# A change to a kernel

A Trainium2 kernel in raw Bass. Each change is traced through the code before it is run; then its result is given, and at the end why.

## The inputs

From the reference program:

~~~python
kernel_name = 'mk_conv_seq_d1_conv_nchw512_a3f8e4'
_drawn_inputs = setup_inputs
def setup_inputs(seed: int = 0):
    np.random.seed(seed)
    _w = jnp.asarray
    def _rec_inputs():
        import jax
        import jax.numpy as jnp
        _gk = jax.random.key(seed)
        x = -9.26e-05 + 0.9999 * jax.random.normal(jax.random.fold_in(_gk, 1), (8, 512, 96, 96), jnp.float32)
        return x
    x = _rec_inputs()
    def _L0_conv_setup():
        import jax, jax.numpy as jnp
        import numpy as np
        NEG_INF = -jnp.inf
        key = jax.random.key(seed)
        ks = jax.random.split(key, 8)
        B, C, H, W = (8, 512, 96, 96)
        IC = max(1, C // 8)
        s = 1.0 / np.sqrt(C)
        x = jax.random.normal(ks[0], (B, C, H, W), dtype=jnp.float32)
        Wq = jax.random.normal(ks[1], (IC, C), dtype=jnp.float32) * s
        bq = jax.random.normal(ks[2], (IC,), dtype=jnp.float32) * s
        Wk = jax.random.normal(ks[3], (IC, C), dtype=jnp.float32) * s
        bk = jax.random.normal(ks[4], (IC,), dtype=jnp.float32) * s
        Wv = jax.random.normal(ks[5], (C, C), dtype=jnp.float32) * s
        bv = jax.random.normal(ks[6], (C,), dtype=jnp.float32) * s
        gamma = jnp.full((1,), 0.5, dtype=jnp.float32)
        return {'x': x, 'Wq': Wq, 'bq': bq, 'Wk': Wk, 'bk': bk, 'Wv': Wv, 'bv': bv, 'gamma': gamma}
    _L0_conv_all = _L0_conv_setup()
    _L0_conv_in = {k: v for k, v in _L0_conv_all.items() if k in ('Wq', 'bq', 'Wk', 'bk', 'Wv', 'bv', 'gamma', )}
    del _L0_conv_all
    return {
        "x": x,
        "L0_conv_Wq": _L0_conv_in["Wq"],
        "L0_conv_bq": _L0_conv_in["bq"],
        "L0_conv_Wk": _L0_conv_in["Wk"],
        "L0_conv_bk": _L0_conv_in["bk"],
        "L0_conv_Wv": _L0_conv_in["Wv"],
        "L0_conv_bv": _L0_conv_in["bv"],
        "L0_conv_gamma": _L0_conv_in["gamma"],
    }
def setup_inputs(seed=0):
    import zlib
    import numpy as np
    out = dict(_drawn_inputs(seed))
    spreads = {}
    factors = {'L0_conv_bk': 8.0, 'L0_conv_bv': 2.693}
    for name, (base, spread) in spreads.items():
        noise = np.random.default_rng([zlib.crc32(name.encode()), seed]).standard_normal(out[name].shape)
        drawn = base * np.exp(spread * noise) if base else spread * noise
        out[name] = jnp.asarray(drawn.astype(out[name].dtype))
    for name, factor in factors.items():
        out[name] = (out[name] * factor).astype(out[name].dtype)
    return out
~~~

## The kernel

This version passes the check below.

~~~python
from contextlib import ExitStack
import numpy as np
import concourse.bass as bass
from concourse import mybir
F32 = mybir.dt.float32
F32R = mybir.dt.float32r
ALU = mybir.AluOpType
ACT = mybir.ActivationFunctionType
AX_X = mybir.AxisListType.X
P = 128
MASKED = -3.0e38
BANK = 512
def build_program(nc, x, wkq_t, bias_kq, wv_t, bv, gamma, ident, diag, out):
    B, C, H, W = x.shape
    kq_kept_out = nc.dram_tensor("keys_queries", (B, P, H * W), F32).ap()
    values = nc.dram_tensor("values", (B, C // P, H * W, P), F32).ap()
    cross_attention(nc, x, wkq_t, bias_kq, wv_t, bv, gamma, ident, diag, kq_kept_out, values, out)
def cross_attention(nc, x, wkq_t, bias_kq, wv_t, bv_d, gamma_d, ident_d, diag_d, keys_queries, values, out):
    B, C, H, W = x.shape
    KT = C // P
    CT = C // P
    IC = wkq_t.shape[1] // 2
    BP = 2 * P
    NB = H * W // BP
    R = 4
    RW = R * W
    NG = H // R
    CH = 2 * R
    NCH = H // CH
    NU = H // R
    UNITS = CT * 2 * NU
    SLOTS = 6
    AHEAD = SLOTS - 1
    EXP_FIRST, EXP_LAST = 1, 7
    NORM_FIRST = 9
    PASS_FIRST = 12
    PER_CT = (NB - PASS_FIRST) // CT
    GAP = 2 * NU // PER_CT
    HELD = NB - PER_CT
    YR = 2 * R
    NY = H // YR
    KQ_PIECES = 10
    assert H == W and NB * BP == H * W and UNITS % SLOTS == 0 and PASS_FIRST + PER_CT * CT == NB
    assert 4 * RW <= 3 * R * P and CT % 2 == 0 and NCH == 12 and NG % 2 == 0 and HELD % KQ_PIECES == 0
    with ExitStack() as ctx:
        def sb(name, shape, dt=F32):
            return ctx.enter_context(nc.sbuf_tensor(name, shape, dt))
        def sem(name):
            return ctx.enter_context(nc.semaphore(name))
        e_row = sb("e_row", [W, H, W])
        e_col = sb("e_col", [H, W, H])
        sums_of = [sb(f"sums{p}", [P, H, W]) for p in range(2)]
        w_hi = sb("w_hi", [P, KT, C], F32R)
        w_lo = sb("w_lo", [P, KT, C], F32R)
        kq_hi = sb("kq_hi", [P, KT, 2 * IC], F32R)
        kq_lo = sb("kq_lo", [P, KT, 2 * IC], F32R)
        x_in = [sb(f"x_in{p}", [P, KT, BP]) for p in range(2)]
        x_hi = [sb(f"x_hi{p}", [P, KT, BP], F32R) for p in range(2)]
        x_lo = [sb(f"x_lo{p}", [P, KT, BP], F32R) for p in range(2)]
        kq_out = sb("kq_out", [2 * IC, BP])
        v_out = [sb(f"v_out{t}", [P, C]) for t in range(2)]
        ring = sb("ring", [P, SLOTS, R, P])
        max_row = sb("max_row", [W, H])
        max_col = sb("max_col", [H, W])
        sum_row = sb("sum_row", [W, H])
        sum_col = sb("sum_col", [H, W])
        ident = sb("ident", [P, P])
        diag = sb("diag", [H, H])
        bkq = sb("bkq", [P, 1])
        bv = sb("bv", [P, CT])
        gamma = sb("gamma", [P, 1])
        gamma_bv = sb("gamma_bv", [P, CT])
        stage = ring[:, :, :, :].rearrange("p s r c -> p (s r c)")
        def k_rows(p):
            return stage[:, p * RW:(p + 1) * RW]
        def k_cols(p):
            return stage[:, (2 + p) * RW:(3 + p) * RW]
        def sum_of(b, ct):
            return sums_of[(b + ct) % 2]
        def kq_of(b):
            return sums_of[(b + 1) % 2]
        def flat(t):
            return t[:, :, :].rearrange("p h w -> p (h w)")
        raw = flat(sum_of(0, 0))
        wv_raw = raw[:, 0:KT * C].rearrange("p (t o) -> p t o", t=KT)
        wkq_raw = raw[:, KT * C:KT * (C + 2 * IC)].rearrange("p (t o) -> p t o", t=KT)
        ps = ctx.enter_context(nc.psum_tensor("ps", [P, 8, BANK], F32))
        V_BANK, KQ_BANK, ROW_BANK, COL_BANK = 0, 2, 4, 6
        params_in = sem("params_in")
        wv_scaled = sem("wv_scaled")
        hi_split = sem("hi_split")
        lo_split = sem("lo_split")
        bias_scaled = sem("bias_scaled")
        x_loaded = [sem(f"x_loaded{p}") for p in range(2)]
        x_hi_done = sem("x_hi_done")
        x_lo_done = sem("x_lo_done")
        v_mm = [sem(f"v_mm{t}") for t in range(2)]
        v_kept = [sem(f"v_kept{t}") for t in range(2)]
        v_stored = [sem(f"v_stored{t}") for t in range(2)]
        kq_mm = sem("kq_mm")
        kq_kept = sem("kq_kept")
        kq_stored = sem("kq_stored")
        kq_loaded = sem("kq_loaded")
        zeros_laid = sem("zeros_laid")
        k_rows_laid = sem("k_rows_laid")
        k_cols_laid = sem("k_cols_laid")
        e_row_mm = sem("e_row_mm")
        e_col_mm = sem("e_col_mm")
        e_row_kept = sem("e_row_kept")
        e_col_kept = sem("e_col_kept")
        max_done = sem("max_done")
        stat_turned = sem("stat_turned")
        joint_done = sem("joint_done")
        shifted = sem("shifted")
        exp_done = sem("exp_done")
        sum_done = sem("sum_done")
        total_done = sem("total_done")
        inv_done = sem("inv_done")
        scaled_row = sem("scaled_row")
        scaled_col = sem("scaled_col")
        p_row_turned = [sem(f"p_row_turned{p}") for p in range(2)]
        p_col_turned = [sem(f"p_col_turned{p}") for p in range(2)]
        p_row_kept = [sem(f"p_row_kept{p}") for p in range(2)]
        p_col_kept = [sem(f"p_col_kept{p}") for p in range(2)]
        v_in = [sem(f"v_in{s}") for s in range(SLOTS)]
        att_mm = sem("att_mm")
        att_kept = sem("att_kept")
        y_loaded = [sem(f"y_loaded{p}") for p in range(2)]
        out_stored = [sem(f"out_stored{r}") for r in range(NY)]
        def chunk_of(e, c):
            return e[:, c * CH:(c + 1) * CH, :]
        def blocks_before(ct, rows, u):
            i, rest = divmod(rows * NU + u - GAP // 2, GAP)
            return [PASS_FIRST + ct * PER_CT + i] if rest == 0 else []
        def held(n):
            b, i = divmod(n, NB)
            return max(b - 1, 0) * HELD + (min(i + 1, HELD) if b else 0)
        block_ = ctx.enter_context(nc.Block())
        @block_.sync
        def _(sp):
            def load_x(n):
                b, i = divmod(n, NB)
                if b == B:
                    return
                if n >= 2:
                    sp.wait_ge(x_hi_done, n - 1)
                    sp.wait_ge(x_lo_done, n - 1)
                sp.dma_start(x_in[n % 2][:, :, :],
                             x[b].rearrange("(t p) h w -> p t (h w)", p=P)[:, :, i * BP:(i + 1) * BP]
                             ).then_inc(x_loaded[n % 2], 16)
            def store_values(n):
                b, i = divmod(n, NB)
                for t in range(2):
                    sp.wait_ge(v_kept[t], n + 1)
                    sp.dma_start(values[b].rearrange("t n c -> n t c")[i * BP + t * P:i * BP + (t + 1) * P, :, :],
                                 v_out[t][:, :].rearrange("p (t c) -> p t c", t=CT)).then_inc(v_stored[t], 16)
            def store_kq(n):
                b, i = divmod(n, NB)
                if b and i < HELD:
                    sp.wait_ge(kq_kept, n + 1)
                    sp.dma_start(keys_queries[b, :, i * BP:(i + 1) * BP], kq_out[:, :]).then_inc(kq_stored, 16)
            def landed(b, ct, r):
                sp.wait_ge(out_stored[r], (b * CT + ct + 1) * 16)
            def load_kq(b, j):
                if j == 0:
                    for r in range(NY):
                        landed(b - 1, CT - 2, r)
                    sp.wait_ge(kq_stored, b * HELD * 16)
                some = slice(j * (HELD // KQ_PIECES) * BP, (j + 1) * (HELD // KQ_PIECES) * BP)
                sp.dma_start(flat(kq_of(b))[:, some], keys_queries[b, :, some]).then_inc(kq_loaded, 16)
            def load_y(b, ct, r):
                sp.dma_start(sum_of(b, ct)[:, r * YR:(r + 1) * YR, :],
                             x[b, ct * P:(ct + 1) * P, r * YR:(r + 1) * YR, :]
                             ).then_inc(y_loaded[(b + ct) % 2], 16)
            def store_y(b, ct, r):
                sp.wait_ge(att_kept, b * UNITS + ct * 2 * NU + NU + (r + 1) * (YR // R))
                sp.dma_start(out[b, ct * P:(ct + 1) * P, r * YR:(r + 1) * YR, :],
                             sum_of(b, ct)[:, r * YR:(r + 1) * YR, :]).then_inc(out_stored[r], 16)
            sp.dma_start(wv_raw, wv_t.rearrange("(t p) o -> p t o", p=P)).then_inc(params_in, 16)
            sp.dma_start(wkq_raw, wkq_t.rearrange("(t p) o -> p t o", p=P)).then_inc(params_in, 16)
            sp.dma_start(gamma[:, :], gamma_d).then_inc(params_in, 16)
            sp.dma_start(bkq[:, :], bias_kq).then_inc(params_in, 16)
            sp.dma_start(bv[:, :], bv_d).then_inc(params_in, 16)
            sp.dma_start(ident[:, :], ident_d).then_inc(params_in, 16)
            sp.dma_start(diag[:, :], diag_d).then_inc(params_in, 16)
            load_x(0)
            load_x(1)
            for n in range(NB):
                load_x(n + 2)
                store_values(n)
                if n == 2:
                    sp.wait_ge(lo_split, 2)
                    for r in range(NY):
                        load_y(0, 0, r)
            for b in range(B):
                more = b + 1 < B
                next_n = (b + 1) * NB
                def block(i):
                    if more:
                        load_x(next_n + i + 2)
                        store_values(next_n + i)
                        store_kq(next_n + i)
                if b:
                    for r in range(NY):
                        landed(b - 1, CT - 1, r)
                        load_y(b, 0, r)
                block(0)
                sp.wait_ge(e_row_mm, (b + 1) * NG)
                sp.wait_ge(e_col_mm, (b + 1) * NG)
                for r in range(NY):
                    load_y(b, 1, r)
                for i in range(1, PASS_FIRST):
                    block(i)
                for k in range(UNITS):
                    ct, u = divmod(k, 2 * NU)
                    rows, u = divmod(u, NU)
                    began = blocks_before(ct, rows, u) if more else []
                    for i in began:
                        load_x(next_n + i + 2)
                    r, rest = divmod(u, YR // R)
                    if rest == 0 and rows and r:
                        store_y(b, ct, r - 1)
                    if rest == 0 and not rows and ct and r == 0:
                        store_y(b, ct - 1, NY - 1)
                    if rest == 1 and not rows and 0 < ct < CT - 1:
                        landed(b, ct - 1, r)
                        load_y(b, ct + 1, r)
                    if rest == 1 and not rows and more and ct == CT - 1 and 0 < r <= KQ_PIECES:
                        load_kq(b + 1, r - 1)
                    for i in began:
                        store_values(next_n + i)
                        store_kq(next_n + i)
                store_y(b, CT - 1, NY - 1)
            for r in range(NY):
                landed(B - 1, CT - 1, r)
            for t in range(2):
                sp.wait_ge(v_stored[t], B * NB * 16)
        @block_.tensor
        def _(pe):
            pe.wait_ge(params_in, 7 * 16)
            pe.wait_ge(hi_split, 2)
            pe.wait_ge(lo_split, 2)
            def block(n):
                p = n % 2
                pe.wait_ge(x_hi_done, n + 1)
                pe.wait_ge(x_lo_done, n + 1)
                for t in range(2):
                    at = slice(t * P, (t + 1) * P)
                    pe.wait_ge(v_kept[t], n)
                    i = 0
                    for k in range(KT):
                        for v, w in ((x_hi, w_hi), (x_hi, w_lo), (x_lo, w_hi)):
                            mm = nc.tensor.matmul(ps[:, V_BANK + t, 0:C], v[p][:, k, at], w[:, k, :],
                                                  start=(i == 0), stop=(i == 3 * KT - 1))
                            i += 1
                    mm.then_inc(v_mm[t], 1)
                pe.wait_ge(kq_kept, max(n - 1, 0))
                i = 0
                for k in range(KT):
                    for w, v in ((kq_hi, x_hi), (kq_hi, x_lo), (kq_lo, x_hi)):
                        mm = nc.tensor.matmul(ps[:, KQ_BANK + p, 0:BP], w[:, k, :], v[p][:, k, :],
                                              start=(i == 0), stop=(i == 3 * KT - 1))
                        i += 1
                mm.then_inc(kq_mm, 1)
            def energies(b):
                pe.wait_ge(att_kept, b * UNITS)
                pe.wait_ge(kq_kept, (b + 1) * NB)
                if b:
                    pe.wait_ge(kq_loaded, b * KQ_PIECES * 16)
                kq = kq_of(b)
                for g in range(NG):
                    p, at = g % 2, b * NG + g
                    pe.wait_ge(k_rows_laid, at + 1)
                    pe.wait_ge(e_row_kept, max(at - 1, 0))
                    for r in range(R):
                        mm = nc.tensor.matmul(ps[0:W, ROW_BANK + p, r * W:(r + 1) * W], kq[:, g * R + r, :],
                                              k_rows(p)[:, r * W:(r + 1) * W], start=True, stop=True)
                    mm.then_inc(e_row_mm, 1)
                    pe.wait_ge(k_cols_laid, at + 1)
                    pe.wait_ge(e_col_kept, max(at - 1, 0))
                    for r in range(R):
                        mm = nc.tensor.matmul(ps[0:H, COL_BANK + p, r * H:(r + 1) * H], kq[:, :, g * R + r],
                                              k_cols(p)[:, r * H:(r + 1) * H], start=True, stop=True)
                    mm.then_inc(e_col_mm, 1)
            def turn_stats(row, col):
                nc.tensor.transpose(ps[0:H, ROW_BANK, 0:W], row[:, :], ident[0:W, 0:W]).then_inc(stat_turned, 1)
                nc.tensor.transpose(ps[0:W, COL_BANK, 0:H], col[:, :], ident[0:H, 0:H]).then_inc(stat_turned, 1)
            def turn_probs(b, c):
                at = b * NCH + c
                pe.wait_ge(scaled_row, at + 1)
                for p in range(2):
                    pe.wait_ge(p_row_kept[p], at)
                    for r in range(R):
                        mm = nc.tensor.transpose(ps[0:W, ROW_BANK + p, r * W:(r + 1) * W],
                                                 e_row[:, c * CH + p * R + r, :], ident[0:W, 0:W])
                    mm.then_inc(p_row_turned[p], 1)
                pe.wait_ge(scaled_col, at + 1)
                for p in range(2):
                    pe.wait_ge(p_col_kept[p], at)
                    for r in range(R):
                        mm = nc.tensor.transpose(ps[0:H, COL_BANK + p, r * H:(r + 1) * H],
                                                 e_col[:, c * CH + p * R + r, :], ident[0:H, 0:H])
                    mm.then_inc(p_col_turned[p], 1)
            def attend(m, rows, u):
                s, bank = m % SLOTS, ROW_BANK + m % 4
                a = e_row if rows else e_col
                pe.wait_ge(v_in[s], (m // SLOTS + 1) * 16)
                pe.wait_ge(att_kept, max(m - 3, 0))
                for r in range(R):
                    mm = nc.tensor.matmul(ps[:, bank, r * W:(r + 1) * W], ring[0:H, s, r, :],
                                          a[:, u * R + r, :], start=True, stop=True)
                mm.then_inc(att_mm, 1)
            for n in range(NB):
                block(n)
            for b in range(B):
                def beside(i):
                    if b + 1 < B:
                        block((b + 1) * NB + i)
                energies(b)
                beside(0)
                pe.wait_ge(max_done, (b + 1) * NG * 2)
                turn_stats(max_row, max_col)
                for i in range(EXP_FIRST, EXP_LAST + 1):
                    beside(i)
                pe.wait_ge(sum_done, (b + 1) * NCH * 2)
                turn_stats(sum_row, sum_col)
                beside(EXP_LAST + 1)
                for c in range(NCH):
                    turn_probs(b, c)
                    if c % 4 == 3:
                        beside(NORM_FIRST + c // 4)
                for p in range(2):
                    pe.wait_ge(p_row_kept[p], (b + 1) * NCH)
                    pe.wait_ge(p_col_kept[p], (b + 1) * NCH)
                for k in range(UNITS):
                    ct, u = divmod(k, 2 * NU)
                    rows, u = divmod(u, NU)
                    for i in blocks_before(ct, rows, u):
                        beside(i)
                    attend(b * UNITS + k, rows, u)
        @block_.scalar
        def _(act):
            act.wait_ge(params_in, 7 * 16)
            nc.scalar.activation(kq_hi[:, :, :], wkq_raw, ACT.Copy).then_inc(hi_split, 1)
            act.wait_ge(wv_scaled, 1)
            nc.scalar.activation(w_hi[:, :, :], wv_raw, ACT.Copy).then_inc(hi_split, 1)
            def split(n):
                p = n % 2
                act.wait_ge(x_loaded[p], (n // 2 + 1) * 16)
                act.wait_ge(v_mm[1], max(n - 1, 0))
                act.wait_ge(kq_mm, max(n - 1, 0))
                nc.scalar.activation(x_hi[p][:, :, :], x_in[p][:, :, :], ACT.Copy).then_inc(x_hi_done, 1)
            def block(n):
                b, i = divmod(n, NB)
                if n + 1 < B * NB:
                    split(n + 1)
                act.wait_ge(v_mm[0], n + 1)
                act.wait_ge(v_stored[0], n * 16)
                nc.scalar.activation(v_out[0][:, :], ps[:, V_BANK, 0:C], ACT.Copy).then_inc(v_kept[0], 1)
                act.wait_ge(kq_mm, n + 1)
                if b and i < HELD:
                    kq = kq_out[:, :]
                    act.wait_ge(kq_stored, held(n - 1) * 16)
                else:
                    kq = flat(kq_of(b))[:, i * BP:(i + 1) * BP]
                    if b and i == HELD:
                        for r in range(NY):
                            act.wait_ge(out_stored[r], ((b - 1) * CT + CT - 1) * 16)
                nc.scalar.activation(kq, ps[:, KQ_BANK + n % 2, 0:BP],
                                     ACT.Identity, bias=bkq[:, 0:1], scale=1.0).then_inc(kq_kept, 1)
            def lay_keys(b, g):
                p, at = g % 2, b * NG + g
                act.wait_ge(e_row_mm, max(at - 1, 0))
                nc.scalar.activation(k_rows(p)[IC:2 * IC, :],
                                     flat(kq_of(b))[0:IC, g * RW:(g + 1) * RW], ACT.Copy).then_inc(k_rows_laid, 1)
                act.wait_ge(e_col_mm, max(at - 1, 0))
                nc.scalar.activation(k_cols(p)[IC:2 * IC, :].rearrange("c (r h) -> c r h", r=R),
                                     kq_of(b)[0:IC, :, g * R:(g + 1) * R].rearrange("c h r -> c r h"),
                                     ACT.Copy).then_inc(k_cols_laid, 1)
            def energies(b):
                act.wait_ge(kq_kept, (b + 1) * NB)
                if b:
                    act.wait_ge(kq_loaded, b * KQ_PIECES * 16)
                act.wait_ge(zeros_laid, b + 1)
                lay_keys(b, 0)
                act.wait_ge(att_mm, b * UNITS)
                for g in range(NG):
                    if g + 1 < NG:
                        lay_keys(b, g + 1)
                    act.wait_ge(e_row_mm, b * NG + g + 1)
                    nc.scalar.activation(e_row[:, g * R:(g + 1) * R, :].rearrange("w h v -> w (h v)"),
                                         ps[0:W, ROW_BANK + g % 2, 0:RW], ACT.Copy).then_inc(e_row_kept, 1)
            def exps(b, c):
                for j, e in enumerate((e_row, e_col)):
                    act.wait_ge(shifted, (b * NCH + c) * 2 + j + 1)
                    nc.scalar.activation(chunk_of(e, c), chunk_of(e, c), ACT.Exp).then_inc(exp_done, 1)
            def keep_rows(b, c):
                for p in range(2):
                    act.wait_ge(p_row_turned[p], b * NCH + c + 1)
                    at = c * CH + p * R
                    nc.scalar.activation(e_row[:, at:at + R, :].rearrange("v h w -> v (h w)"),
                                         ps[0:W, ROW_BANK + p, 0:RW], ACT.Copy).then_inc(p_row_kept[p], 1)
            def load_values(m):
                b, k = divmod(m, UNITS)
                ct, u = divmod(k, 2 * NU)
                rows, u = divmod(u, NU)
                s = m % SLOTS
                if m >= SLOTS:
                    act.wait_ge(att_mm, m - SLOTS + 1)
                v = values[b, ct].rearrange("(h w) c -> h w c", w=W)
                if rows:
                    src = v[u * R:(u + 1) * R, :, :].rearrange("r w c -> w r c")
                else:
                    src = v[:, u * R:(u + 1) * R, :]
                act.dma_start(ring[0:H, s, :, :], src).then_inc(v_in[s], 16)
            split(0)
            for n in range(NB):
                block(n)
            for b in range(B):
                def beside(i):
                    if b + 1 < B:
                        block((b + 1) * NB + i)
                energies(b)
                beside(0)
                for t in range(2):
                    act.wait_ge(v_stored[t], (b + 1) * NB * 16)
                act.wait_ge(e_row_mm, (b + 1) * NG)
                act.wait_ge(e_col_mm, (b + 1) * NG)
                for m in range(AHEAD):
                    load_values(b * UNITS + m)
                c = 0
                for i in range(EXP_FIRST, EXP_LAST + 1):
                    beside(i)
                    while c * (EXP_LAST - EXP_FIRST + 1) < NCH * (i - EXP_FIRST + 1):
                        exps(b, c)
                        c += 1
                beside(EXP_LAST + 1)
                for c in range(NCH):
                    keep_rows(b, c)
                    if c % 4 == 3:
                        beside(NORM_FIRST + c // 4)
                for k in range(UNITS):
                    ct, u = divmod(k, 2 * NU)
                    rows, u = divmod(u, NU)
                    if k + AHEAD < UNITS:
                        load_values(b * UNITS + k + AHEAD)
                    for i in blocks_before(ct, rows, u):
                        beside(i)
        @block_.vector
        def _(dve):
            dve.wait_ge(params_in, 7 * 16)
            nc.vector.tensor_scalar(wv_raw, wv_raw, gamma[:, 0:1], None, ALU.mult).then_inc(wv_scaled, 1)
            nc.vector.tensor_scalar(gamma_bv[:, :], bv[:, :], gamma[:, 0:1], None,
                                    ALU.mult).then_inc(bias_scaled, 1)
            dve.wait_ge(hi_split, 1)
            nc.vector.tensor_tensor(kq_lo[:, :, :], wkq_raw, kq_hi[:, :, :].bitcast(F32),
                                    ALU.subtract).then_inc(lo_split, 1)
            dve.wait_ge(wv_scaled, 1)
            dve.wait_ge(hi_split, 2)
            nc.vector.tensor_tensor(w_lo[:, :, :], wv_raw, w_hi[:, :, :].bitcast(F32),
                                    ALU.subtract).then_inc(lo_split, 1)
            dve.wait_ge(bias_scaled, 1)
            def split(n):
                p = n % 2
                dve.wait_ge(x_hi_done, n + 1)
                dve.wait_ge(v_mm[1], max(n - 1, 0))
                dve.wait_ge(kq_mm, max(n - 1, 0))
                nc.vector.tensor_tensor(x_lo[p][:, :, :], x_in[p][:, :, :], x_hi[p][:, :, :].bitcast(F32),
                                        ALU.subtract).then_inc(x_lo_done, 1)
            def block(n):
                if n + 1 < B * NB:
                    split(n + 1)
                dve.wait_ge(v_mm[1], n + 1)
                dve.wait_ge(v_stored[1], n * 16)
                nc.vector.tensor_copy(v_out[1][:, :], ps[:, V_BANK + 1, 0:C]).then_inc(v_kept[1], 1)
            def energies(b):
                dve.wait_ge(att_mm, b * UNITS)
                for g in range(NG):
                    at = b * NG + g
                    lines = slice(g * R, (g + 1) * R)
                    dve.wait_ge(e_col_mm, at + 1)
                    nc.vector.tensor_tensor(
                        e_col[:, lines, :], ps[0:H, COL_BANK + g % 2, 0:RW].rearrange("h (w g) -> h w g", w=R),
                        diag[:, :].unsqueeze(1).to_broadcast([H, R, H]), ALU.add).then_inc(e_col_kept, 1)
                    dve.wait_ge(e_row_kept, at + 1)
                    nc.vector.tensor_reduce(max_row[:, lines], e_row[:, lines, :], AX_X,
                                            ALU.max).then_inc(max_done, 1)
                    dve.wait_ge(e_col_kept, at + 1)
                    nc.vector.tensor_reduce(max_col[:, lines], e_col[:, lines, :], AX_X,
                                            ALU.max).then_inc(max_done, 1)
            def join_maxima(b):
                dve.wait_ge(stat_turned, b * 4 + 2)
                nc.vector.tensor_tensor(max_col[:, :], ps[0:H, ROW_BANK, 0:W], max_col[:, :],
                                        ALU.max).then_inc(joint_done, 1)
                nc.vector.tensor_tensor(max_row[:, :], ps[0:W, COL_BANK, 0:H], max_row[:, :],
                                        ALU.max).then_inc(joint_done, 1)
            def sums(b, c):
                for j, (e, total) in enumerate(((e_row, sum_row), (e_col, sum_col))):
                    dve.wait_ge(exp_done, (b * NCH + c) * 2 + j + 1)
                    nc.vector.tensor_reduce(total[:, c * CH:(c + 1) * CH], chunk_of(e, c), AX_X,
                                            ALU.add).then_inc(sum_done, 1)
            def join_sums(b):
                dve.wait_ge(stat_turned, b * 4 + 4)
                nc.vector.tensor_tensor(sum_col[:, :], ps[0:H, ROW_BANK, 0:W], sum_col[:, :],
                                        ALU.add).then_inc(total_done, 1)
                nc.vector.tensor_tensor(sum_row[:, :], ps[0:W, COL_BANK, 0:H], sum_row[:, :],
                                        ALU.add).then_inc(total_done, 1)
                dve.wait_ge(total_done, b * 2 + 2)
                nc.vector.reciprocal(sum_row[:, :], sum_row[:, :]).then_inc(inv_done, 1)
                nc.vector.reciprocal(sum_col[:, :], sum_col[:, :]).then_inc(inv_done, 1)
                dve.wait_ge(inv_done, b * 2 + 2)
            def scale_cols(c):
                nc.vector.tensor_tensor(chunk_of(e_col, c), chunk_of(e_col, c),
                                        sum_col[:, c * CH:(c + 1) * CH].unsqueeze(2).to_broadcast([H, CH, H]),
                                        ALU.mult).then_inc(scaled_col, 1)
            def keep_cols(b, c):
                for p in range(2):
                    dve.wait_ge(p_col_turned[p], b * NCH + c + 1)
                    at = c * CH + p * R
                    nc.vector.tensor_copy(e_col[:, at:at + R, :].rearrange("g w h -> g (w h)"),
                                          ps[0:H, COL_BANK + p, 0:RW]).then_inc(p_col_kept[p], 1)
            def keep_unit(b, m, ct, rows, u):
                into = sum_of(b, ct)
                got = ps[:, ROW_BANK + m % 4, 0:RW]
                dve.wait_ge(att_mm, m + 1)
                if rows:
                    part = into[:, u * R:(u + 1) * R, :].rearrange("p h w -> p (h w)")
                    nc.vector.tensor_tensor(part, got, part, ALU.add).then_inc(att_kept, 1)
                else:
                    part = into[:, :, u * R:(u + 1) * R]
                    nc.vector.scalar_tensor_tensor(part, got.rearrange("p (r h) -> p h r", r=R),
                                                   gamma_bv[:, ct:ct + 1], part, ALU.add,
                                                   ALU.add).then_inc(att_kept, 1)
            split(0)
            for n in range(NB):
                block(n)
            for b in range(B):
                def beside(i):
                    if b + 1 < B:
                        block((b + 1) * NB + i)
                energies(b)
                beside(0)
                join_maxima(b)
                c = 0
                for i in range(EXP_FIRST, EXP_LAST + 1):
                    beside(i)
                    while c * (EXP_LAST - EXP_FIRST + 1) < NCH * (i - EXP_FIRST + 1):
                        sums(b, c)
                        c += 1
                join_sums(b)
                scale_cols(0)
                beside(EXP_LAST + 1)
                for c in range(NCH):
                    if c + 1 < NCH:
                        scale_cols(c + 1)
                    keep_cols(b, c)
                    if c % 4 == 3:
                        beside(NORM_FIRST + c // 4)
                for k in range(UNITS):
                    ct, u = divmod(k, 2 * NU)
                    rows, u = divmod(u, NU)
                    for i in blocks_before(ct, rows, u):
                        beside(i)
                    if u == 0 and rows:
                        dve.wait_ge(att_kept, b * UNITS + k)
                    elif u == 0:
                        dve.wait_ge(y_loaded[(b + ct) % 2], (b * CT // 2 + ct // 2 + 1) * NY * 16)
                    keep_unit(b, b * UNITS + k, ct, rows, u)
        @block_.gpsimd
        def _(pool):
            for b in range(B):
                if b:
                    pool.wait_ge(att_mm, b * UNITS - SLOTS + 3)
                nc.gpsimd.memset(stage[0:IC, 0:4 * RW], 0.0).then_inc(zeros_laid, 1)
                pool.wait_ge(joint_done, (b + 1) * 2)
                for c in range(NCH):
                    for e, top in ((e_row, max_row), (e_col, max_col)):
                        nc.gpsimd.tensor_tensor(
                            chunk_of(e, c), chunk_of(e, c),
                            top[:, c * CH:(c + 1) * CH].unsqueeze(2).to_broadcast([H, CH, H]),
                            ALU.subtract).then_inc(shifted, 1)
                pool.wait_ge(inv_done, (b + 1) * 2)
                for c in range(NCH):
                    nc.gpsimd.tensor_tensor(
                        chunk_of(e_row, c), chunk_of(e_row, c),
                        sum_row[:, c * CH:(c + 1) * CH].unsqueeze(2).to_broadcast([W, CH, W]),
                        ALU.mult).then_inc(scaled_row, 1)
def kernel(x, L0_conv_Wq, L0_conv_bq, L0_conv_Wk, L0_conv_bk, L0_conv_Wv, L0_conv_bv, L0_conv_gamma):
    import concourse.bacc as bacc
    from concourse.bass_utils import run_bass_kernel_spmd
    x = np.ascontiguousarray(x)
    wq, wk, wv = np.asarray(L0_conv_Wq), np.asarray(L0_conv_Wk), np.asarray(L0_conv_Wv)
    side = x.shape[2]
    arrays = {
        "x": x,
        "wkq_t": np.ascontiguousarray(np.concatenate([wk, wq]).T),
        "bias_kq": np.concatenate([np.asarray(L0_conv_bk), np.asarray(L0_conv_bq)]).reshape(P, 1),
        "wv_t": np.ascontiguousarray(wv.T),
        "bv": np.ascontiguousarray(np.asarray(L0_conv_bv).reshape(-1, P).T),
        "gamma": np.ascontiguousarray(np.tile(np.asarray(L0_conv_gamma), P).reshape(P, 1)),
        "ident": np.eye(P, dtype=np.float32),
        "diag": np.where(np.eye(side, dtype=bool), np.float32(MASKED), np.float32(0)).astype(np.float32),
    }
    nc = bacc.Bacc("TRN2", target_bir_lowering=False, num_devices=1)
    args = [nc.dram_tensor(f"{n}_dram", a.shape, F32, kind="ExternalInput").ap() for n, a in arrays.items()]
    out = nc.dram_tensor("out_dram", x.shape, F32, kind="ExternalOutput").ap()
    build_program(nc, *args, out)
    r = run_bass_kernel_spmd(nc, [{f"{n}_dram": a for n, a in arrays.items()}], core_ids=[0])
    return r.results[0]["out_dram"]
~~~

## The check

Each version is built for the chip and then run in the instruction-level simulator with its race detector on. The run must end, and the outputs must be finite and agree with the reference within bounds. A version can fail by a data race, a semaphore race, a deadlock, NaN or inf, wrong values, a read of memory that it has not written, or a refusal by the build. The simulator fills memory that was never written with NaN and refuses most reads of bytes that still belong to an earlier tile.

## Change 1, to the kernel above

~~~diff
--- before.py
+++ after.py
@@ -41,7 +41,7 @@
     NY = H // YR
     KQ_PIECES = 10
     assert H == W and NB * BP == H * W and UNITS % SLOTS == 0 and PASS_FIRST + PER_CT * CT == NB
-    assert 4 * RW <= 3 * R * P and CT % 2 == 0 and NCH == 12 and NG % 2 == 0 and HELD % KQ_PIECES == 0
+    assert 6 * RW <= AHEAD * R * P and CT % 2 == 0 and NCH == 12 and NG % 2 == 0 and HELD % KQ_PIECES == 0
     with ExitStack() as ctx:
         def sb(name, shape, dt=F32):
             return ctx.enter_context(nc.sbuf_tensor(name, shape, dt))
@@ -75,6 +75,8 @@
             return stage[:, p * RW:(p + 1) * RW]
         def k_cols(p):
             return stage[:, (2 + p) * RW:(3 + p) * RW]
+        def q_cols(p):
+            return stage[:, (4 + p) * RW:(5 + p) * RW]
         def sum_of(b, ct):
             return sums_of[(b + ct) % 2]
         def kq_of(b):
@@ -103,7 +105,8 @@
         kq_loaded = sem("kq_loaded")
         zeros_laid = sem("zeros_laid")
         k_rows_laid = sem("k_rows_laid")
-        k_cols_laid = sem("k_cols_laid")
+        k_cols_laid = [sem(f"k_cols_laid{p}") for p in range(2)]
+        q_cols_laid = sem("q_cols_laid")
         e_row_mm = sem("e_row_mm")
         e_col_mm = sem("e_col_mm")
         e_row_kept = sem("e_row_kept")
@@ -276,10 +279,12 @@
                         mm = nc.tensor.matmul(ps[0:W, ROW_BANK + p, r * W:(r + 1) * W], kq[:, g * R + r, :],
                                               k_rows(p)[:, r * W:(r + 1) * W], start=True, stop=True)
                     mm.then_inc(e_row_mm, 1)
-                    pe.wait_ge(k_cols_laid, at + 1)
+                    pe.wait_ge(k_cols_laid[p], at // 2 + 1)
+                    pe.wait_ge(q_cols_laid, at + 1)
                     pe.wait_ge(e_col_kept, max(at - 1, 0))
                     for r in range(R):
-                        mm = nc.tensor.matmul(ps[0:H, COL_BANK + p, r * H:(r + 1) * H], kq[:, :, g * R + r],
+                        mm = nc.tensor.matmul(ps[0:H, COL_BANK + p, r * H:(r + 1) * H],
+                                              q_cols(p)[:, r * H:(r + 1) * H],
                                               k_cols(p)[:, r * H:(r + 1) * H], start=True, stop=True)
                     mm.then_inc(e_col_mm, 1)
             def turn_stats(row, col):
@@ -373,10 +378,11 @@
                 act.wait_ge(e_row_mm, max(at - 1, 0))
                 nc.scalar.activation(k_rows(p)[IC:2 * IC, :],
                                      flat(kq_of(b))[0:IC, g * RW:(g + 1) * RW], ACT.Copy).then_inc(k_rows_laid, 1)
-                act.wait_ge(e_col_mm, max(at - 1, 0))
-                nc.scalar.activation(k_cols(p)[IC:2 * IC, :].rearrange("c (r h) -> c r h", r=R),
-                                     kq_of(b)[0:IC, :, g * R:(g + 1) * R].rearrange("c h r -> c r h"),
-                                     ACT.Copy).then_inc(k_cols_laid, 1)
+                if p == 0:
+                    act.wait_ge(e_col_mm, max(at - 1, 0))
+                    nc.scalar.activation(k_cols(0)[IC:2 * IC, :].rearrange("c (r h) -> c r h", r=R),
+                                         kq_of(b)[0:IC, :, g * R:(g + 1) * R].rearrange("c h r -> c r h"),
+                                         ACT.Copy).then_inc(k_cols_laid[0], 1)
             def energies(b):
                 act.wait_ge(kq_kept, (b + 1) * NB)
                 if b:
@@ -570,8 +576,24 @@
         def _(pool):
             for b in range(B):
                 if b:
-                    pool.wait_ge(att_mm, b * UNITS - SLOTS + 3)
+                    pool.wait_ge(att_mm, b * UNITS - SLOTS + AHEAD)
                 nc.gpsimd.memset(stage[0:IC, 0:4 * RW], 0.0).then_inc(zeros_laid, 1)
+                pool.wait_ge(kq_kept, (b + 1) * NB)
+                if b:
+                    pool.wait_ge(kq_loaded, b * KQ_PIECES * 16)
+                pool.wait_ge(zeros_laid, b + 1)
+                for g in range(NG):
+                    p = g % 2
+                    some = slice(g * R, (g + 1) * R)
+                    pool.wait_ge(e_col_mm, max(b * NG + g - 1, 0))
+                    nc.gpsimd.tensor_copy(q_cols(p).rearrange("c (r h) -> c r h", r=R),
+                                          kq_of(b)[:, :, some].rearrange("c h r -> c r h")).then_inc(q_cols_laid, 1)
+                    if p:
+                        pool.wait_ge(q_cols_laid, b * NG + g + 1)
+                        nc.gpsimd.tensor_copy(k_cols(1)[IC:2 * IC, :].rearrange("c (r h) -> c r h", r=R),
+                                              kq_of(b)[0:IC, :, some].rearrange("c h r -> c r h")
+                                              ).then_inc(k_cols_laid[1], 1)
+                        pool.wait_ge(k_cols_laid[1], (b * NG + g) // 2 + 1)
                 pool.wait_ge(joint_done, (b + 1) * 2)
                 for c in range(NCH):
                     for e, top in ((e_row, max_row), (e_col, max_col)):
~~~

### Trace

1. Hunks in order.
 - Assert: `6 * RW <= AHEAD * R * P` replaces `4 * RW <= 3 * R * P`.
 - `q_cols(p)`: a view of `stage` (the ring), columns (4+p)*RW to (5+p)*RW.
 - Semaphores: `k_cols_laid` becomes a pair, one per parity; `q_cols_laid` is new.
 - Tensor `energies`: waits on `k_cols_laid[p]` at at//2+1 and on `q_cols_laid` at at+1; the stationary operand is now `q_cols(p)`.
 - Scalar `lay_keys`: column keys, and the `e_col_mm` wait, only for even g.
 - Pool: the `att_mm` threshold moves to b*UNITS-SLOTS+AHEAD, and a loop over 24 groups copies `q_cols`, plus `k_cols(1)` for odd g.

2. Sizes. H=W=96, R=4, RW=384, NG=24, UNITS=192, and a slot is R*P=512 elements. 6*384=2304 <= 5*512=2560, so the assert holds. `k_rows` covers 0..767, `k_cols` 768..1535, `q_cols(0)` 1536..1919 and `q_cols(1)` 1920..2303. The new views lie in slots 3 and 4, slot 4 ending at 2560. No two views overlap and no space is added.

3. Does the pool write slots 3 and 4 while the previous batch's values are in use? For b=1, the wait is `att_mm` >= 192-6+5 = 191, so units 0..190 have completed. Unit 189 is slot 3 (189%6), unit 190 is slot 4, unit 191 is slot 5. Only slot 5 may be live, and no view reaches it. The old threshold 189 would have covered only slots 0..2, so the raise is needed and exact. For b=7 it is 1343, and the last unit 1343 is again slot 5. The value DMAs into slots 3 and 4 landed before those units, since `attend` waits on `v_in`. Closed.

4. Can the next value loads overwrite `q_cols` early? Scalar issues `load_values(b*UNITS + m)` for m=0..4 only after `act.wait_ge(e_col_mm, (b + 1) * NG)`. That count means all matmuls reading `q_cols` have completed, and each followed its pool copy through `q_cols_laid`. Slot 5 is loaded later. The explicit wait stands in `energies`' caller, so the wait removed from odd `lay_keys` is not the one relied on. Closed.

5. Source of the copies. `kq_of(b)` is written by scalar activations and, for b>0, by ten sync DMAs. The pool waits `kq_kept` >= (b+1)*36 and `kq_loaded` >= b*160. The latter is the full total of all pieces issued so far. Pieces for b+1 are issued only beside the last channel pass of batch b, which cannot be reached without the pool's shifts in that batch, so they cannot fill in the count. For b=0 all 36 blocks go straight into `sums1` by scalar. Every byte is written before the first read.

6. Who overwrites the source? `load_y(b, 1, r)` writes `sum_of(b, 1)`, the same buffer as `kq_of(b)`. Sync first waits `e_row_mm` and `e_col_mm` at (b+1)*24. Group 23 waited on `q_cols_laid` 24 and `k_cols_laid[1]` 12, so every pool read has ended. Even groups' scalar reads end through `k_cols_laid[0]` likewise. Closed.

7. Counts on `k_cols_laid`. b=0: g=0 needs [0]>=1, g=1 needs [1]>=1, g=2 needs [0]>=2, g=23 needs [1]>=12. b=1: at=24 needs [0]>=13; twelve came from batch 0 and the thirteenth is this copy. b=7, g=23: at=191 needs [1]>=96 = 8*12. Each semaphore has one incrementing engine, scalar or pool, so no count can be met by the other engine's increments. The pool's self-wait `(b * NG + g) // 2 + 1` gives 1 at g=1 and 96 at the end, matching its own increments.

8. Buffer reuse in the group loop. Before the copy for at=2 the pool waits `e_col_mm` >= 1, so group 0, the last reader of `q_cols(0)`, is done. At at=25 it waits >= 24, so group 23, last reader of parity 1, is done. The `k_cols(1)` copy follows the same wait. `k_cols(0)` keeps its scalar wait at-1. The stationary operand is read by the matmuls counted in `e_col_mm`. Closed.

9. Zeros under the keys. `k_cols(1)[0:IC]` is zeroed by the pool memset, and the pool waits `zeros_laid` before any copy, so `q_cols_laid` carries that order to the tensor engine. `k_rows` and `k_cols(0)` are covered by scalar's own `zeros_laid` wait. The key copy writes partitions 64..127, the memset 0..63. Disjoint. `q_cols` needs no zeros: the copy fills all 128 partitions.

10. The Trainium skill's GPSIMD page warns that consecutive Pool instructions do not hold its cores to one another when one reads what a different core just wrote. Here the copies read `kq_of(b)`, never written by the pool. The later shifts read `e_row`, `e_col` and maxima, after `joint_done`. The hazard does not arise, and the odd groups wait on their own semaphores besides.

11. Values. Before, the stationary slice was `kq[:, :, g*R+r]`, 128 by 96 over h. Now `q_cols(p)[:, r*H + h]` = kq[:, h, g*R+r], through "c h r -> c r h" at the source. Rows 0..63 hold keys multiplied by zeros, rows 64..127 queries against keys. `k_cols(1)` has the former scalar expression with a plain copy. All fp32; results are identical.

12. Legality. The pool operands are fp32 SBUF, no PSUM, partitions stepping through dim 0. The `k_cols(1)` copy reads from partition 0 and writes at 64. The pool's cores serve 16 partitions each, and the skill does not say whether a Pool copy may have input and output starting apart; this leaves some doubt. The views have equal shapes, [64,4,96] on both sides, and [128,4,96] for the query copy.

13. Deadlock? Tensor group 0 needs the pool's first copy, which needs `kq_kept` 36, produced by scalar and tensor before `energies(0)`. Pool g=2 needs `e_col_mm` 1, and tensor group 0 needs only pool g=0. Tensor group 1 needs pool g=1, whose wait is 0. In general pool g waits on group g-2. For b>0 the pool waits `att_mm` 191, which needs only the pool's finished work of the previous batch, its last `scaled_row`. The batch's `kq_kept` blocks do not need the pool's new copies. Scalar at g+1 waits on groups g-1 only. No cycle.

14. Weighing. No fault found. The riskiest access is the pool's write of `q_cols(1)` into slot 4 while the previous batch is ending; `pool.wait_ge(att_mm, b * UNITS - SLOTS + AHEAD)` closes it, with the `e_col_mm` wait before the reloads on the other side. The remaining doubt is the partition-shifted pool copy. The forecast is a pass.

Verdict before the run: it passes the check (chance of passing: 90 in 100).

### Result

The version passed the check.

## Why change 1 passed

A near version failed with a data race:

~~~text
RaceCondition: Serialization hazard (Pool instruction with Q7 core 4 writing SBUF partitions 64-79 then Pool instruction with Q7 core 0 writing SBUF partitions 64-79): the earlier instruction is Pool instruction #7 and engine Pool is only synchronized with Pool instructions through #5 when the current instruction issues; two Q7 cores both reading, or both writing, the same 16 SBUF partitions at the same time can corrupt data and hang the Pool engine (seen on trn2 hardware). Make the Pool engine wait for the earlier instruction's completion before it issues the current one.
Earlier instruction:
[cut]
~~~

From that version to this one:

~~~diff
--- before.py
+++ after.py
@@ -590,7 +590,9 @@
                                           kq_of(b)[:, :, some].rearrange("c h r -> c r h")).then_inc(q_cols_laid, 1)
                     if p:
+                        pool.wait_ge(q_cols_laid, b * NG + g + 1)
                         nc.gpsimd.tensor_copy(k_cols(1)[IC:2 * IC, :].rearrange("c (r h) -> c r h", r=R),
                                               kq_of(b)[0:IC, :, some].rearrange("c h r -> c r h")
                                               ).then_inc(k_cols_laid[1], 1)
+                        pool.wait_ge(k_cols_laid[1], (b * NG + g) // 2 + 1)
                 pool.wait_ge(joint_done, (b + 1) * 2)
                 for c in range(NCH):
~~~

The riskiest place is the odd-group `k_cols(1)` copy. It writes partitions 64 to 127, with its output starting at 64. The `q_cols(p)` copy before it writes all 128, starting at 0. Pool's cores are counted from the operand's start, so core 4 of the `q_cols` copy and core 0 of the key copy both write partitions 64-79. The columns differ, but the message's rule is that two Q7 cores must not both write the same 16 partitions at once. That rule comes from the message.

`pool.wait_ge(q_cols_laid, b * NG + g + 1)` makes the key copy wait for the `q_cols` copy of its own group. `pool.wait_ge(k_cols_laid[1], (b * NG + g) // 2 + 1)` guards the other direction: the next `q_cols` copy waits only for `e_col_mm` >= b*24+g, which covers groups through g-1, not group g that consumes the key copy.

The near version lacks both lines. Its message, core 4 then core 0 on 64-79, fits a `q_cols` copy followed by the key copy, so likely the first missing wait. Removing only the second is not run. In the kernel before the change, Scalar laid these keys, so no Pool copy started at 64.

The trace in hindsight. The forecast was right, but the deciding hazard was missed. Step 10 took the cross-core rule only for reads of fresh writes and said "The hazard does not arise"; two writes to partitions 64-79 by cores 4 and 0 are the hazard. It mentioned the two waits only as "besides", though the near version fails without them. Step 14 names "the pool's write of `q_cols(1)` into slot 4" as riskiest; the riskiest is the `k_cols(1)` copy starting at 64. Step 12's doubt about a copy reading from 0 and writing at 64 is settled for the build and simulator only; its chip behaviour is not run.

To carry over. When consecutive Pool compute instructions use operands with different start partitions, map each one's cores from its own start, and check for a completion wait in both directions wherever different cores both read, or both write, the same 16 partitions, even at disjoint columns.
